# A change to a kernel

A Trainium2 kernel in raw Bass. Each change is traced through the code before it is run; then its result is given, and at the end why.

## The inputs

From the reference program:

~~~python
kernel_name = 'mk_early_fusion_d1_tok_img768_r4_32cb4b'
~~~

The reference program's inputs, by name, type and shape:

~~~text
x: float32 [64, 3, 224, 224]
txt: float32 [64, 32, 192]
L0_tok_W: float32 [192, 768]
L0_tok_b: float32 [192]
L0_tok_class_token: float32 [1, 192]
L0_tok_pos_embed: float32 [197, 192]
L0_attn_Wq: float32 [192, 768]
L0_attn_Wk: float32 [192, 768]
L0_attn_Wv: float32 [192, 384]
L0_attn_Wg: float32 [192, 384]
L0_attn_Wo: float32 [384, 192]
L0_attn_gn_weight: float32 [384]
L0_attn_gn_bias: float32 [384]
L0_ffn_gate_w: float32 [8, 192]
L0_ffn_gate_b: float32 [8]
L0_ffn_W1: float32 [8, 192, 192]
L0_ffn_B1: float32 [8, 192]
L0_ffn_W3: float32 [8, 192, 192]
L0_ffn_B3: float32 [8, 192]
L0_ffn_W2: float32 [8, 96, 192]
L0_ffn_B2: float32 [8, 192]
L0_ffn_Ws1: float32 [192, 192]
L0_ffn_Bs1: float32 [192]
L0_ffn_Ws3: float32 [192, 192]
L0_ffn_Bs3: float32 [192]
L0_ffn_Ws2: float32 [96, 192]
L0_ffn_Bs2: float32 [192]
~~~

## The kernel

This version passes the check below. Parts that the changes do not touch are left out, as marked.

~~~python
from contextlib import ExitStack
import concourse.bass as bass
from concourse import mybir
P = 128
F32 = mybir.dt.float32
F32R = mybir.dt.float32r
ALU = mybir.AluOpType
ACT = mybir.ActivationFunctionType
AX_X = mybir.AxisListType.X
IMAGES = 64
PAIRS = IMAGES // 2
D = 192
DB = D - P
PATCHES = 196
PDIM = 768
PCH = PDIM // P
TXT = 32
T = PATCHES + 1 + TXT
TT = 2 * T
SECOND = T - P
CH = 4
IMG_ROWS1 = P - TXT
H = 6
DQK = 128
DV = 64
HV = H * DV
HVC = HV // P
SC = T + (T - P)
E = 8
G = 4
I = 96
E1 = E + 1
HID = E1 * I
FC = -(-HID // P)
# ... lines 35 to 39 left out
LO_ROW = 32
W_V = 2 * H * DQK
W_G = W_V + HV
# ... lines 43 to 57 stand in the diff
    ctx = ExitStack()
    with ctx:
        def sb(name, shape, dt=F32):
            return ctx.enter_context(nc.sbuf_tensor(name, shape, dt))
        def sem(name):
            return ctx.enter_context(nc.semaphore(name))
# ... lines 64 to 70 stand in the diff
        b_13 = sb("b_13", [P, FC, 4])
        ident = sb("ident", [P, P])
        heads64 = sb("heads64", [P, P])
        rot_tab = sb("rot_tab", [P, 4, T])
        mask = sb("mask", [P, H, SC])
        sel = sb("sel", [P, FC, P], F32R)
# ... lines 77 to 89 stand in the diff
        hid2 = sb("hid2", [P, CH, D])
        outp = sb("outp", [P, CH, D])
# ... lines 92 to 95 left out
        mv2 = sb("mv2", [P, CH, 2])
        rstd2 = sb("rstd2", [P, CH])
# ... lines 98 to 107 stand in the diff
        prob = sb("prob", [P, 2, SC])
        rbn = sb("rbn", [P, 2 * HVC, 6])
        rmv = sb("rmv", [P, 2 * HVC, 2])
# ... lines 111 to 124 stand in the diff
            return qk[:, 4 * c, :]
        def gate(c):
            return qk[:, 4 * c + 1, :]
        psA = ctx.enter_context(nc.psum_tensor("psA", [P, 4, 512], F32))
        psF = ctx.enter_context(nc.psum_tensor("psF", [P, 4, 512], F32))
# ... lines 130 to 133 left out
        s_zero = sem("s_zero")
        s_set = sem("s_set")
        s_sel = sem("s_sel")
# ... lines 137 to 143 left out
        s_x1T = sem("s_x1T")
        s_x1hi = sem("s_x1hi")
# ... lines 146 to 152 left out
        s_gproj = sem("s_gproj")
# ... lines 154 to 166 left out
        s_res = sem("s_res")
        s_ln2 = sem("s_ln2")
        s_rstd2 = sem("s_rstd2")
        s_norm2 = sem("s_norm2")
        s_x2T = sem("s_x2T")
# ... lines 172 to 177 stand in the diff
        s_combhi = sem("s_combhi")
        s_comblo = sem("s_comblo")
        s_spread = sem("s_spread")
        s_weight = sem("s_weight")
        s_up = sem("s_up")
        s_up1 = sem("s_up1")
        s_prod = sem("s_prod")
# ... lines 185 to 187 left out
        s_glu = sem("s_glu")
        s_exout = sem("s_exout")
        s_down = sem("s_down")
        s_out = sem("s_out")
        s_store = sem("s_store")
        QKV = 2 * H + CH
        LN_OPS = 2 * CH + 1
        GN_OPS = 16
# ... lines 196 to 202 stand in the diff
            return not isinstance(p, int) or p > 0
        def body(steps, p):
            ahead = not isinstance(p, int) or p < PAIRS - 1
            def do(name, *args):
                if name in steps:
                    steps[name](*args)
            def ex(name, *args):
                if later(p):
                    do(name, p - 1, *args)
            def nxt(name):
# ... lines 213 to 247 stand in the diff
                    steps[name](0)
            body(steps, 0)
            body(steps, 1)
# ... lines 251 to 259 stand in the diff
        @block.sync
        def _(sp):
            n = [0]
            def const(dst, src):
                n[0] += 1
                sp.dma_start(dst, src).then_inc(s_const, 16)
            for i in range(2 * len(PIECES)):
                lo, hi = PIECES[i // 2]
# ... lines 268 to 299 left out
            def load(p):
                if later(p):
                    sp.wait_ge(s_tok, nth(1, p, -1))
                else:
                    sp.wait_ge(s_zero, 1)
                sp.dma_start(patch[:, :, 1:1 + PATCHES], a["patches"][bass.ds(p, 1), :, :, :].rearrange(
                    "a p c t -> (a p) c t")).then_inc(s_patch, 16)
            def embed_text(p):
                if later(p):
                    sp.wait_ge(s_hid2, nth(2, p, -1))
# ... lines 310 to 329 stand in the diff
            def project(p, n):
                if n < 2 * H:
                    pool.wait_ge(s_swap, 2 * nth(2 * H, p, n))
                    s = swap[:, n % 2, :].rearrange("p (b t) -> p b t", b=2)
                    k = 2 * (n % 2) + 1
                    nc.gpsimd.tensor_tensor(s, s, rot_tab[:, k:k + 1, :].to_broadcast([P, 2, T]),
# ... lines 336 to 340 left out
            def attn_scale(p):
                for c in range(HVC):
                    pool.wait_ge(s_scaled, nth(2 * HVC, p, 2 * c + 1))
# ... lines 344 to 362 stand in the diff
                lo, hi = PIECES[i // 2]
                dst = (wA_hi if i % 2 == 0 else wB_hi)[:, lo:hi]
                act.wait_ge(s_stage[i % 2], (16 if i % 2 == 0 else 32) * (i // 2 + 1))
# ... lines 366 to 372 stand in the diff
                if later(p):
                    act.wait_ge(s_gproj, nth(HVC, p, -1))
# ... lines 375 to 380 stand in the diff
                if n < 2 * H:
                    if n >= 2 or later(p):
                        act.wait_ge(s_rot, nth(2 * H, p, n - 2))
                    nc.scalar.activation(swap[0:64, n % 2, :], bank[64:P, 0:TT], ACT.Copy).then_inc(s_swap, 1)
                    nc.scalar.activation(swap[64:P, n % 2, :], bank[0:64, 0:TT], ACT.Copy).then_inc(s_swap, 1)
                else:
                    if n == 2 * H and later(p):
                        act.wait_ge(s_pv, nth(2 * H, p, -1))
                    nc.scalar.activation(val[:, n - 2 * H, :], bank[:, 0:HV], ACT.Copy).then_inc(s_val, 1)
            def mix(p, h):
                if h % 2 == 1:
                    c = h // 2
                    act.wait_ge(s_pv, nth(2 * H, p, 2 * h + 1))
                    nc.scalar.activation(ret(c), psA[:, 3 - c % 2, 0:TT], ACT.Copy).then_inc(s_ret, 1)
            def attn_gate(p):
                for c in range(HVC):
                    act.wait_ge(s_gproj, nth(HVC, p, c))
                    nc.scalar.activation(gate(c), psA[:, c, 0:TT], ACT.Tanh, scale=0.5).then_inc(s_tanh, 1)
            def split2(p):
# ... lines 400 to 409 stand in the diff
            def combine(p):
# ... lines 411 to 440 stand in the diff
                dve.wait_ge(s_whi, i + 1)
                if i % 2 == 0:
# ... lines 443 to 449 stand in the diff
            nc.vector.tensor_tensor(embed[:, 0, :], embed[:, 0, :], hid[:, 0, :], ALU.add).then_inc(s_set, 1)
            nc.vector.tensor_tensor(embed[0:IMG_ROWS1, 1, :], embed[0:IMG_ROWS1, 1, :], hid[0:IMG_ROWS1, 1, :],
                                    ALU.add).then_inc(s_set, 1)
# ... lines 453 to 459 stand in the diff
                dve.wait_ge(s_tok, nth(1, p, 0))
                nc.vector.tensor_tensor(hid4[:, :, 0, :], psA[:, 0:2, 0:D],
                                        embed[:, 0:1, :].to_broadcast([P, 2, D]), ALU.add).then_inc(s_hid, 1)
                nc.vector.tensor_tensor(hid4[0:IMG_ROWS1, :, 1, :], psA[0:IMG_ROWS1, 0:2, D:2 * D],
                                        embed[0:IMG_ROWS1, 1:2, :].to_broadcast([IMG_ROWS1, 2, D]),
                                        ALU.add).then_inc(s_hid, 1)
            def layer_norm(p, src, bn, mv, rstd, s_stat, s_rstd, s_done):
# ... lines 467 to 473 left out
                nc.vector.tensor_tensor(rstd[:, :], mv[:, :, 1], rstd[:, :], ALU.add).then_inc(s_stat, 1)
                dve.wait_ge(s_rstd, nth(1, p, 0))
                for c in range(CH):
                    nc.vector.tensor_scalar(normed[:, c, :], src[:, c, :], mv[:, c, 0:1], rstd[:, c:c + 1],
                                            ALU.subtract, ALU.mult).then_inc(s_done, 1)
# ... lines 479 to 511 stand in the diff
                        dve.wait_ge(s_wo, nth(2, p, -1))
                    k = 2 * (n % 2)
                    nc.vector.tensor_tensor(qk[:, n, :].rearrange("p (b t) -> p b t", b=2),
# ... lines 515 to 522 stand in the diff
                    dve.wait_ge(s_score, nth(2 * H, p, n))
                    if h > 0 or later(p):
                        dve.wait_ge(s_pv, nth(2 * H, p, n - 2))
                    nc.vector.tensor_tensor(prob[:, b, :], psA[:, b, 0:SC], mask[:, h, :], ALU.mult).then_inc(s_prob, 1)
            def mix(p, h):
# ... lines 528 to 532 left out
            def group_norm(p):
# ... lines 534 to 540 left out
                for i in range(2 * HVC):
                    last = nc.vector.bn_aggr(rmv[:, i, :], rbn[:, i, :])
# ... lines 543 to 557 left out
            def attn_scale(p):
# ... lines 559 to 581 left out
            def route(p):
# ... lines 583 to 589 left out
                def rank(values, n, ties, out):
# ... lines 591 to 594 left out
                    b_ = cmp_b[:, 0:CH * n * n]
# ... lines 596 to 598 left out
                    link(nc.vector.tensor_tensor(b4, other, own, ALU.is_equal))
                    link(nc.vector.tensor_tensor(by_row(b_, n * n), by_row(b_, n * n),
# ... lines 601 to 608 stand in the diff
                dve.wait_ge(s_exp, nth(1, p, 0))
                link(nc.vector.reduce_sum(few[:, 1, 0:CH], by_row(lg[:, 1, :], E), axis=AX_X))
                link(nc.vector.reciprocal(few[:, 2, 0:CH], few[:, 1, 0:CH]))
                link(nc.vector.tensor_tensor(by_row(lg[:, 2, :], E), by_row(lg[:, 1, :], E),
                                             few[:, 2, 0:CH, None].to_broadcast([P, CH, E]), ALU.mult))
                link(nc.vector.tensor_tensor(by_row(lg[:, 3, :], E), by_row(lg[:, 2, :], E),
# ... lines 615 to 621 left out
                rank(lg[:, 4, :], E, tie_e[:, :], lg[:, 0, :])
                if later(p):
                    dve.wait_ge(s_combT, nth(1, p, -1))
                nc.vector.scalar_tensor_tensor(comb[:, :, 0:E], by_row(lg[:, 0, :], E), 2.0, by_row(lg[:, 2, :], E),
                                               ALU.is_lt, ALU.mult).then_inc(s_top, 1)
# ... lines 627 to 648 stand in the diff
                dve.wait_ge(s_prod, nth(2 * FC, p, 2 * c + 1))
# ... lines 650 to 696 stand in the diff
                    pe.wait_ge(s_hid2, nth(2, p, -1))
                for b in range(2):
                    for k in range(2):
                        m, t0 = (P, 0) if k == 0 else (IMG_ROWS1, SECOND)
                        for c in range(PCH):
                            last = nc.tensor.matmul(psA[0:m, b, k * D:(k + 1) * D], patch[:, 2 * c + b, t0:t0 + m],
                                                    w_tok[:, c, :], start=(c == 0), stop=(c == PCH - 1))
                last.then_inc(s_tok, 1)
            def to_columns(bankA, bankB, s_done):
                for c in range(CH):
                    t = slice(row_col(c), row_col(c) + P)
                    last = nc.tensor.transpose(bankA[:, t], normed[:, c, 0:P], ident[:, :])
                last.then_inc(s_done, 1)
                for c in range(CH):
                    t = slice(row_col(c), row_col(c) + P)
                    last = nc.tensor.transpose(bankB[0:DB, t], normed[:, c, P:D], ident[:, :])
                last.then_inc(s_done, 1)
# ... lines 714 to 719 left out
            def project(p, n):
                bank = psA[:, n % 4, :]
# ... lines 722 to 724 left out
                elif n >= 4:
                    pe.wait_ge(s_swap, 2 * nth(2 * H, p, n - 4))
                    pe.wait_ge(s_cos, nth(2 * H, p, n - 4))
# ... lines 728 to 736 stand in the diff
                for b in range(2):
                    if h == 0:
                        pe.wait_ge(s_val, nth(CH, p, b))
                    else:
                        pe.wait_ge(s_prob, nth(2 * H, p, 2 * h - 2 + b))
                    t0 = b * T
# ... lines 743 to 746 left out
            def mix(p, h):
                c = h // 2
                bank = psA[:, 3 - c % 2, :]
                rows = slice(64 * (h % 2), 64 * (h % 2) + 64)
# ... lines 751 to 762 left out
            def group_norm(p):
                pe.wait_ge(s_ret, nth(HVC, p, HVC - 1))
                pe.wait_ge(s_gn, nth(GN_OPS, p, 8))
                nc.tensor.matmul(psA[:, 3, 0:4 * HVC], heads64[:, :], rmv[:, :, :].rearrange("p i s -> p (i s)"),
                                 start=True, stop=True).then_inc(s_gnsum, 1)
            def attn_gate(p):
# ... lines 769 to 775 stand in the diff
                    for k in range(2):
                        t0 = row_col(2 * b + k)
                        for c in range(HVC):
                            last = nc.tensor.matmul(psA[:, b, k * D:(k + 1) * D], ret(c)[:, t0:t0 + P], w_o[:, c, :],
                                                    start=(c == 0), stop=(c == HVC - 1))
                    last.then_inc(s_wo, 1)
# ... lines 782 to 839 stand in the diff
    pos = np.arange(T, dtype=np.float32)
    inv_freq = np.float32(1.0) / np.float32(10000.0) ** (np.arange(half, dtype=np.float32) / np.float32(half))
    angles = (inv_freq[:, None] * pos[None, :]).astype(np.float32).astype(np.float64)
    zeta = (np.arange(half, dtype=np.float64) + half) / DQK
    rot = np.zeros((P, 4, T), np.float32)
# ... lines 845 to 859 left out
    sel = np.zeros((P, FC * P), np.float32)
# ... lines 861 to 867 left out
def kernel(x, txt, L0_tok_W, L0_tok_b, L0_tok_class_token, L0_tok_pos_embed, L0_attn_Wq, L0_attn_Wk, L0_attn_Wv,
# ... lines 869 to 875 left out
    def f(v):
        return np.asarray(v)
    def experts(w, ws):
        return np.concatenate([f(w), f(ws)[None]]).transpose(1, 0, 2).reshape(D, HID, 2)
# ... lines 880 to 892 stand in the diff
    ps = 16
    patches = f(x).reshape(PAIRS, 2, 3, n, ps, n, ps).transpose(0, 2, 4, 6, 1, 3, 5)
    patches = patches.reshape(PAIRS, PCH, P, 2, PATCHES).transpose(0, 2, 1, 3, 4).reshape(PAIRS, P, PCH * 2, PATCHES)
# ... lines 896 to 918 left out
~~~

## The check

Each version is built for the chip and then run in the instruction-level simulator with its race detector on. The run must end, and the outputs must be finite and agree with the reference within bounds. A version can fail by a data race, a semaphore race, a deadlock, NaN or inf, wrong values, a read of memory that it has not written, or a refusal by the build. The simulator fills memory that was never written with NaN and refuses most reads of bytes that still belong to an earlier tile. The race detector takes semaphore waits and drains, with what follows from them, as order. Queue order serves between TensorE's matmuls and transposes, except in the row-tile case below; on another engine it does not order a compute instruction's write after an earlier compute instruction's read, whatever the distance. It also counts as data races, when nothing orders them, two engines on one PSUM bank and 32-partition quadrant, reads included; two matmuls from different row tiles of one tiling mode into one bank and quadrant; and two Pool instructions in which different Q7 cores both read or both write the same 16 partitions, the cores being counted from each operand's start partition. A wait on an engine's compute instruction covers its earlier compute instructions. Most reads of SBUF or PSUM bytes last written under another tensor's name are refused, padding included.

## Change 1, to the kernel above

~~~diff
--- before.py
+++ after.py
@@ -43,15 +43,20 @@
 W_F = W_G + HV
 def ffn_rows(c):
     return P if c < FC - 1 else LAST
-SPLIT = W_F + 4 * P
-W_R = SPLIT
-W_UP = SPLIT + E
-def ffn_col(c, part):
-    base = W_F if c == 0 else W_UP + (c - 1) * 4 * P
-    return base + part * ffn_rows(c)
-WCOLS = W_UP + 4 * (HID - P)
-UPC = WCOLS - W_UP
-PIECES = [(0, W_UP // 2), (W_UP // 2, W_UP), (W_UP, W_UP + UPC // 2), (W_UP + UPC // 2, WCOLS)]
+W_R = W_F
+W_UP = W_R + E
+WCOLS = W_UP + 4 * HID
+FFC = WCOLS - W_F
+PIECES = ([(i * W_F // 2, (i + 1) * W_F // 2) for i in range(2)]
+          + [(W_F + i * 1156, min(W_F + (i + 1) * 1156, WCOLS)) for i in range(3)])
+PIECE = max(b - a for a, b in PIECES)
+def up_col(c, part):
+    return W_UP + c * 4 * P + part * ffn_rows(c)
+ROUND = ([("logits",)] + [("up", 0, part) for part in range(4)] + [("route",)] + [("up", 1, part) for part in range(4)]
+         + [("combine",), ("spread", 0), ("spread", 1)]
+         + [x for c in range(2, FC) for x in [("up", c, part) for part in range(4)] + [("spread", c)]])
+def bank_of(*item):
+    return ROUND.index(item) % 4
 def row_col(c):
     return (c // 2) * T + (c % 2) * SECOND
 def fusion_kernel(nc, a):
@@ -64,7 +69,7 @@
         wA_hi = sb("wA_hi", [P, WCOLS], F32R)
         wA_lo = sb("wA_lo", [P, WCOLS], F32R)
         wB_hi = sb("wB_hi", [P, WCOLS], F32R)
-        wB_lo = sb("wB_lo", [P, UPC], F32R)
+        wB_lo = sb("wB_lo", [P, FFC], F32R)
         w_tok = sb("w_tok", [P, PCH, D])
         w_o = sb("w_o", [P, HVC, D])
         w_2 = sb("w_2", [P, FC, D])
@@ -77,13 +82,13 @@
         tie_g = sb("tie_g", [P, G * G])
         tie_e = sb("tie_e", [P, E * E])
         embed = sb("embed", [P, 2, D])
-        b_2f = sb("b_2f", [LO_ROW + E1, D])
         b_2hi = sb("b_2hi", [LO_ROW + E1, D], F32R)
         b_2lo = sb("b_2lo", [LO_ROW + E1, D], F32R)
         gate_b = sb("gate_b", [P, E])
         gn_w = sb("gn_w", [P, HVC])
         gn_b = sb("gn_b", [P, HVC])
         neg_half = sb("neg_half", [P, 2 * H])
+        zeros = sb("zeros", [P, 1, 1])
         patch = sb("patch", [P, PCH * 2, 1 + PATCHES])
         hid = sb("hid", [P, CH, D])
         normed = sb("normed", [P, CH, D])
@@ -98,10 +103,11 @@
         x1A_hi = sb("x1A_hi", [P, TT], F32R)
         x1A_lo = sb("x1A_lo", [P, TT], F32R)
         x1B = sb("x1B", [P, TT], F32R)
+        x1B_z = sb("x1B_z", [P, TT], F32R)
         x2A_hi = sb("x2A_hi", [P, TT], F32R)
         x2A_lo = sb("x2A_lo", [P, TT], F32R)
         x2B = sb("x2B", [P, TT], F32R)
-        x2B_up = sb("x2B_up", [P, TT], F32R)
+        x2B_z = sb("x2B_z", [P, TT], F32R)
         swap = sb("swap", [P, 2, TT])
         qk = sb("qk", [P, 2 * H, TT])
         val = sb("val", [P, CH, HV])
@@ -111,14 +117,15 @@
         gn = sb("gn", [P, 8, 2 * HVC])
         lg = sb("lg", [P, 5, CH * E])
         few = sb("few", [P, 6, CH * G])
-        cmp_a = sb("cmp_a", [P, CH * E * E])
-        cmp_b = sb("cmp_b", [P, CH * E * E])
+        flat = prob[:, :, :].rearrange("p b s -> p (b s)")
+        cmp_a, cmp_b = flat[:, 0:CH * E * E], flat[:, CH * E * E:2 * CH * E * E]
         comb = sb("comb", [P, CH, E1])
         combR = sb("combR", [64, TT], F32R)
         gT = sb("gT", [P, FC, TT])
         glu = sb("glu", [P, 2, 2, TT])
         th = sb("th", [P, TT])
-        stage = [gT[:, :, :].rearrange("p c t -> p (c t)")[:, i * (UPC // 2):(i + 1) * (UPC // 2)] for i in range(2)]
+        stage = [gT[:, :, :].rearrange("p c t -> p (c t)")[:, i * PIECE:(i + 1) * PIECE] for i in range(2)]
+        b_2f = prob[0:LO_ROW + E1, 0, 0:D]
         sel_in = qk[:, 0:2, :].rearrange("p a t -> p (a t)")[:, 0:FC * P]
         GN_IN, GN_MEAN, GN_SQ, GN_RSTD, GN_SCALE, GN_T, GN_SHIFT = range(7)
         def ret(c):
@@ -172,6 +179,8 @@
         s_x2hi = sem("s_x2hi")
         s_x2lo = sem("s_x2lo")
         s_logit = sem("s_logit")
+        s_lgcol = sem("s_lgcol")
+        s_lgrow = sem("s_lgrow")
         s_top = sem("s_top")
         s_exp = sem("s_exp")
         s_combT = sem("s_combT")
@@ -196,7 +205,7 @@
         TOP_OPS = 20
         CONSTS = 21
         SET_B2 = 1
-        SET_ALL = 7
+        SET_ALL = 10
         def nth(per_pair, p, k):
             return per_pair * p + (k + 1)
         def later(p):
@@ -213,35 +222,76 @@
                 if ahead:
                     do(name, p + 1)
             nxt("load")
-            ex("norm2")
-            for n in range(QKV):
-                do("project", p, n)
-                if n == 2:
-                    ex("split2")
-                if n == 4:
-                    ex("route")
-                if n == 8:
-                    ex("combine")
-                if n >= 9:
-                    ex("spread", n - 9)
-            for h in range(H + 1):
-                if h < H:
-                    do("score", p, h)
-                if h < 4:
-                    ex("expert", h)
-                if h > 0:
-                    do("mix", p, h - 1)
+            ex("logits")
+            ex("up", 0)
+            do("project", p, 0)
+            ex("act", 0)
+            do("project", p, 1)
+            ex("route")
+            ex("tanh", 0)
+            ex("glu", 0)
+            do("project", p, 2)
+            do("project", p, 3)
+            ex("up", 1)
+            do("project", p, 4)
+            ex("act", 1)
+            ex("tanh", 1)
+            do("project", p, 5)
+            ex("glu", 1)
+            ex("combine")
+            do("project", p, 6)
+            ex("spread", 0)
+            ex("spread", 1)
+            ex("weigh", 0)
+            ex("weigh", 1)
+            ex("residual")
+            for c, first, end in ((2, 7, 10), (3, 10, 13)):
+                do("project", p, first)
+                ex("up", c)
+                do("project", p, first + 1)
+                ex("act", c)
+                ex("spread", c)
+                ex("tanh", c)
+                do("project", p, first + 2)
+                ex("glu", c)
+                ex("weigh", c)
+            do("project", p, 13)
+            do("score", p, 0)
+            do("project", p, 14)
+            do("project", p, 15)
+            do("score", p, 1)
+            do("mix", p, 0)
+            for c, h in ((4, 2), (5, 4)):
+                ex("up", c)
+                do("score", p, h)
+                ex("act", c)
+                ex("spread", c)
+                ex("tanh", c)
+                do("mix", p, h - 1)
+                do("score", p, h + 1)
+                ex("glu", c)
+                ex("weigh", c)
+                do("mix", p, h)
+            do("mix", p, H - 1)
             do("group_norm", p)
             do("attn_gate", p)
-            ex("expert", 4)
+            ex("up", 6)
             do("attn_scale", p)
+            ex("act", 6)
+            ex("spread", 6)
+            ex("tanh", 6)
             do("attn_out", p)
+            ex("glu", 6)
+            ex("weigh", 6)
+            ex("down", 0)
             nxt("embed")
-            ex("expert", 5)
+            do("norm2", p)
+            ex("finish", 0)
+            do("split2", p)
             nxt("norm1")
-            ex("expert", 6)
+            ex("down", 1)
+            ex("finish", 1)
             nxt("split1")
-            ex("down")
         def program(eng, steps):
             for name in ("load", "embed", "norm1", "split1"):
                 if name in steps:
@@ -251,9 +301,11 @@
             with eng.Fori(2, PAIRS - 1) as p:
                 body(steps, p)
             body(steps, PAIRS - 1)
-            for name, args in ([("norm2", ()), ("split2", ()), ("route", ()), ("combine", ())]
-                               + [("spread", (c,)) for c in range(FC)]
-                               + [("expert", (c,)) for c in range(FC)] + [("down", ())]):
+            for name, *args in ([("logits",), ("up", 0), ("act", 0), ("route",), ("tanh", 0),
+                                 ("glu", 0), ("up", 1), ("act", 1), ("tanh", 1),
+                                 ("glu", 1), ("combine",), ("spread", 0), ("spread", 1), ("weigh", 0), ("weigh", 1), ("residual",)]
+                                + [(s, c) for c in range(2, FC) for s in ("up", "act", "spread", "tanh", "glu", "weigh")]
+                                + [(s, b) for b in range(2) for s in ("down", "finish")]):
                 if name in steps:
                     steps[name](PAIRS - 1, *args)
         block = ctx.enter_context(nc.Block())
@@ -310,20 +362,20 @@
                 for b in range(2):
                     sp.dma_start(hid[IMG_ROWS1:P, 2 * b + 1, :], a["txt"][bass.ds(p * 2 + b, 1), :, :].rearrange(
                         "b t d -> (b t) d")).then_inc(s_txt, 16)
-            def down(p):
-                for b in range(2):
-                    sp.wait_ge(s_out, nth(2, p, b))
-                    img = a["out"][bass.ds(p * 2 + b, 1), :, :].rearrange("a t d -> (a t) d")
-                    sp.dma_start(img[0:P, :], outp[:, 2 * b, :]).then_inc(s_store, 16)
-                    sp.dma_start(img[P:T, :], outp[P - SECOND:P, 2 * b + 1, :]).then_inc(s_store, 16)
-            program(sp, {"load": load, "embed": embed_text, "down": down})
+            def finish(p, b):
+                sp.wait_ge(s_out, nth(2, p, b))
+                img = a["out"][bass.ds(p * 2 + b, 1), :, :].rearrange("a t d -> (a t) d")
+                sp.dma_start(img[0:P, :], outp[:, 2 * b, :]).then_inc(s_store, 16)
+                sp.dma_start(img[P:T, :], outp[P - SECOND:P, 2 * b + 1, :]).then_inc(s_store, 16)
+            program(sp, {"load": load, "embed": embed_text, "finish": finish})
             sp.wait_ge(s_store, 64 * PAIRS)
         @block.gpsimd
         def _(pool):
             nc.gpsimd.memset(patch[:, :, 0:1], 0.0).then_inc(s_zero, 1)
             nc.gpsimd.memset(comb[:, :, E:E1], 1.0).then_inc(s_zero, 1)
             nc.gpsimd.memset(neg_half[:, :], -0.5).then_inc(s_zero, 1)
-            pool.wait_ge(s_zero, 3)
+            nc.gpsimd.memset(zeros[:, :, :], 0.0).then_inc(s_zero, 1)
+            pool.wait_ge(s_zero, 4)
             def norm1(p):
                 pool.wait_ge(s_ln1, nth(LN_OPS, p, LN_OPS - 1))
                 nc.gpsimd.tensor_tensor(rstd1[:, :], rstd1[:, :], neg_half[:, 0:CH], ALU.pow).then_inc(s_rstd1, 1)
@@ -344,19 +396,21 @@
                     pool.wait_ge(s_gate, nth(HVC, p, c))
                     nc.gpsimd.tensor_tensor(ret(c), ret(c), gate(c), ALU.mult).then_inc(s_gated, 1)
             def norm2(p):
-                if later(p):
-                    pool.wait_ge(s_store, 64 * nth(1, p, -1))
                 pool.wait_ge(s_ln2, nth(LN_OPS, p, LN_OPS - 1))
                 nc.gpsimd.tensor_tensor(rstd2[:, :], rstd2[:, :], neg_half[:, 0:CH], ALU.pow).then_inc(s_rstd2, 1)
-                nc.gpsimd.tensor_copy(outp[:, :, :], hid2[:, :, :]).then_inc(s_res, 1)
-            def expert(p, c):
+            def residual(p):
+                if later(p):
+                    pool.wait_ge(s_store, 64 * nth(1, p, -1))
+                nc.gpsimd.tensor_tensor(outp[:, :, :], hid2[:, :, :], zeros[:, :, :].to_broadcast([P, CH, D]),
+                                        ALU.add).then_inc(s_res, 1)
+            def weigh(p, c):
                 r = ffn_rows(c)
                 pool.wait_ge(s_glu, nth(FC, p, c))
                 pool.wait_ge(s_weight, nth(FC, p, c))
                 nc.gpsimd.tensor_tensor(gT[0:r, c, :], gT[0:r, c, :], glu[0:r, c % 2, 1, :],
                                         ALU.mult).then_inc(s_exout, 1)
             program(pool, {"norm1": norm1, "project": project, "group_norm": group_norm,
-                           "attn_scale": attn_scale, "norm2": norm2, "expert": expert})
+                           "attn_scale": attn_scale, "norm2": norm2, "residual": residual, "weigh": weigh})
         @block.scalar
         def _(act):
             for i in range(2 * len(PIECES)):
@@ -366,7 +420,7 @@
                 nc.scalar.activation(dst, stage[i % 2][:, 0:hi - lo], ACT.Copy).then_inc(s_whi, 1)
             act.wait_ge(s_const, 16 * CONSTS)
             act.wait_ge(s_set, SET_B2)
-            nc.scalar.activation(b_2hi[:, :], b_2f[:, :], ACT.Copy).then_inc(s_sel, 1)
+            nc.scalar.activation(b_2hi[:, :], b_2f, ACT.Copy).then_inc(s_sel, 1)
             nc.scalar.activation(sel[:, :, :].rearrange("p c r -> p (c r)"), sel_in, ACT.Copy).then_inc(s_sel, 1)
             def split1(p):
                 act.wait_ge(s_x1T, nth(2, p, 0))
@@ -375,6 +429,7 @@
                 nc.scalar.activation(x1A_hi[:, :], psA[:, 2, 0:TT], ACT.Copy).then_inc(s_x1hi, 1)
                 act.wait_ge(s_x1T, nth(2, p, 1))
                 nc.scalar.activation(x1B[0:DB, :], psA[0:DB, 3, 0:TT], ACT.Copy).then_inc(s_x1hi, 1)
+                nc.scalar.activation(x1B_z[0:DB, :], psA[0:DB, 3, 0:TT], ACT.Copy).then_inc(s_x1hi, 1)
             def project(p, n):
                 bank = psA[:, n % 4, :]
                 act.wait_ge(s_proj, nth(QKV, p, n))
@@ -400,10 +455,15 @@
                 act.wait_ge(s_x2T, nth(2, p, 0))
                 if later(p):
                     act.wait_ge(s_up, nth(4 * FC, p, -1))
-                nc.scalar.activation(x2A_hi[:, :], psF[:, 0, 0:TT], ACT.Copy).then_inc(s_x2hi, 1)
+                nc.scalar.activation(x2A_hi[:, :], psF[:, 2, 0:TT], ACT.Copy).then_inc(s_x2hi, 1)
                 act.wait_ge(s_x2T, nth(2, p, 1))
-                nc.scalar.activation(x2B[0:DB, :], psF[0:DB, 1, 0:TT], ACT.Copy).then_inc(s_x2hi, 1)
-                nc.scalar.activation(x2B_up[DB:P, :], psF[0:DB, 1, 0:TT], ACT.Copy).then_inc(s_x2hi, 1)
+                nc.scalar.activation(x2B[0:DB, :], psF[0:DB, 3, 0:TT], ACT.Copy).then_inc(s_x2hi, 1)
+                nc.scalar.activation(x2B_z[DB:P, :], psF[0:DB, 3, 0:TT], ACT.Copy).then_inc(s_x2hi, 1)
+            def logits(p):
+                act.wait_ge(s_logit, nth(1, p, 0))
+                if later(p):
+                    act.wait_ge(s_glu, nth(FC, p, -1))
+                nc.scalar.activation(th[0:E, :], psF[0:E, bank_of("logits"), 0:TT], ACT.Copy).then_inc(s_lgcol, 1)
             def route(p):
                 act.wait_ge(s_top, nth(TOP_OPS, p, 1))
                 nc.scalar.activation(lg[:, 1, :], lg[:, 0, :], ACT.Exp).then_inc(s_exp, 1)
@@ -411,30 +471,35 @@
                 act.wait_ge(s_combT, nth(1, p, 0))
                 if later(p):
                     act.wait_ge(s_down, nth(2, p, -1))
-                nc.scalar.activation(combR[0:E1, :], psF[0:E1, 3, 0:TT], ACT.Copy).then_inc(s_combhi, 1)
+                nc.scalar.activation(combR[0:E1, :], psF[0:E1, bank_of("combine"), 0:TT], ACT.Copy).then_inc(s_combhi, 1)
             def spread(p, c):
                 r = ffn_rows(c)
                 act.wait_ge(s_spread, nth(FC, p, c))
-                nc.scalar.activation(gT[0:r, c, :], psF[0:r, c % 4, 0:TT], ACT.Copy).then_inc(s_weight, 1)
-            def expert(p, c):
+                nc.scalar.activation(gT[0:r, c, :], psF[0:r, bank_of("spread", c), 0:TT], ACT.Copy).then_inc(s_weight, 1)
+            def act_(p, c):
                 r = ffn_rows(c)
                 if c >= 2 or later(p):
                     act.wait_ge(s_exout, nth(FC, p, c - 2))
                 for part in range(2):
                     act.wait_ge(s_up, nth(4 * FC, p, 4 * c + part))
-                    nc.scalar.activation(glu[0:r, c % 2, part, :], psF[0:r, part, 0:TT], ACT.Identity,
+                    nc.scalar.activation(glu[0:r, c % 2, part, :], psF[0:r, bank_of("up", c, part), 0:TT], ACT.Identity,
                                          bias=b_13[0:r, c, part:part + 1]).then_inc(s_up1, 1)
+            def tanh(p, c):
+                r = ffn_rows(c)
+                if c == 0:
+                    act.wait_ge(s_lgrow, nth(1, p, 0))
                 act.wait_ge(s_clip, nth(2 * FC, p, 2 * c))
                 if c >= 1 or later(p):
                     act.wait_ge(s_glu, nth(FC, p, c - 1))
                 nc.scalar.activation(th[0:r, :], glu[0:r, c % 2, 0, :], ACT.Tanh, scale=ALPHA / 2).then_inc(s_sig, 1)
             program(act, {"split1": split1, "project": project, "mix": mix, "attn_gate": attn_gate,
-                          "split2": split2, "route": route, "combine": combine, "spread": spread,
-                          "expert": expert})
+                          "split2": split2, "logits": logits, "route": route, "combine": combine,
+                          "spread": spread, "act": act_, "tanh": tanh})
         @block.vector
         def _(dve):
-            nc.vector.memset(b_2f[:, :], 0.0).then_inc(s_set, 1)
-            nc.vector.memset(combR[:, :].bitcast(mybir.dt.uint32), 0).then_inc(s_set, 1)
+            nc.vector.memset(b_2f, 0.0).then_inc(s_set, 1)
+            for rows in (combR[:, :], x1B_z[DB:P, :], x2B_z[0:DB, :], wB_lo[0:DB, W_F:FFC]):
+                nc.vector.memset(rows.bitcast(mybir.dt.uint32), 0).then_inc(s_set, 1)
             for i in range(2 * len(PIECES)):
                 lo, hi = PIECES[i // 2]
                 st = stage[i % 2][:, 0:hi - lo]
@@ -443,7 +508,7 @@
                     nc.vector.tensor_tensor(wA_lo[:, lo:hi], st, wA_hi[:, lo:hi].bitcast(F32),
                                             ALU.subtract).then_inc(s_wlo, 1)
                 else:
-                    r, off = (0, 0) if hi <= W_UP else (DB, W_UP)
+                    r, off = (0, 0) if hi <= W_F else (DB, W_F)
                     nc.vector.tensor_tensor(wB_lo[r:r + DB, lo - off:hi - off], st[r:r + DB, :],
                                             wB_hi[r:r + DB, lo:hi].bitcast(F32), ALU.subtract).then_inc(s_wlo, 1)
             dve.wait_ge(s_const, 16 * CONSTS)
@@ -453,7 +518,7 @@
             nc.vector.tensor_scalar(gn_w[:, :], gn[:, GN_IN, 0:HVC], 0.5, None, ALU.mult).then_inc(s_set, 1)
             nc.vector.tensor_scalar(gn_b[:, :], gn[:, GN_IN, HVC:2 * HVC], 0.5, None, ALU.mult).then_inc(s_set, 1)
             dve.wait_ge(s_sel, 1)
-            nc.vector.tensor_tensor(b_2lo[:, :], b_2f[:, :], b_2hi[:, :].bitcast(F32), ALU.subtract).then_inc(s_set, 1)
+            nc.vector.tensor_tensor(b_2lo[:, :], b_2f, b_2hi[:, :].bitcast(F32), ALU.subtract).then_inc(s_set, 1)
             dve.wait_ge(s_set, SET_ALL)
             hid4 = hid[:, :, :].rearrange("p (b k) d -> p b k d", k=2)
             def embed_image(p):
@@ -479,33 +544,34 @@
             def norm1(p):
                 dve.wait_ge(s_hid, nth(2, p, 1))
                 dve.wait_ge(s_txt, 32 * nth(1, p, 0))
-                if not isinstance(p, int) or p > 1:
-                    dve.wait_ge(s_x2T, nth(2, p - 2, 1))
+                if later(p):
+                    dve.wait_ge(s_x2T, nth(2, p, -1))
                 layer_norm(p, hid, bn1, mv1, rstd1, s_ln1, s_rstd1, s_norm1)
             def norm2(p):
-                if not isinstance(p, int) or p < PAIRS - 1:
-                    dve.wait_ge(s_x1T, nth(2, p + 1, 1))
+                dve.wait_ge(s_x1T, nth(2, p, 1))
                 dve.wait_ge(s_hid2, nth(2, p, 1))
                 layer_norm(p, hid2, bn2, mv2, rstd2, s_ln2, s_rstd2, s_norm2)
             def split1(p):
-                dve.wait_ge(s_x1hi, nth(2, p, 0))
+                dve.wait_ge(s_x1hi, nth(3, p, 0))
                 nc.vector.tensor_tensor(x1A_lo[:, :], psA[:, 2, 0:TT], x1A_hi[:, :].bitcast(F32),
                                         ALU.subtract).then_inc(s_x1lo, 1)
-                dve.wait_ge(s_x1hi, nth(2, p, 1))
+                dve.wait_ge(s_x1hi, nth(3, p, 2))
                 nc.vector.tensor_tensor(x1B[DB:P, :], psA[0:DB, 3, 0:TT], x1B[0:DB, :].bitcast(F32),
                                         ALU.subtract).then_inc(s_x1lo, 1)
             def split2(p):
                 dve.wait_ge(s_x2hi, nth(3, p, 0))
-                nc.vector.tensor_tensor(x2A_lo[:, :], psF[:, 0, 0:TT], x2A_hi[:, :].bitcast(F32),
+                nc.vector.tensor_tensor(x2A_lo[:, :], psF[:, 2, 0:TT], x2A_hi[:, :].bitcast(F32),
                                         ALU.subtract).then_inc(s_x2lo, 1)
                 dve.wait_ge(s_x2hi, nth(3, p, 2))
-                nc.vector.tensor_tensor(x2B[DB:P, :], psF[0:DB, 1, 0:TT], x2B[0:DB, :].bitcast(F32),
+                nc.vector.tensor_tensor(x2B[DB:P, :], psF[0:DB, 3, 0:TT], x2B[0:DB, :].bitcast(F32),
                                         ALU.subtract).then_inc(s_x2lo, 1)
             def add_sin(p, n):
                 dve.wait_ge(s_cos, nth(2 * H, p, n))
                 dve.wait_ge(s_sin, nth(2 * H, p, n))
                 nc.vector.tensor_tensor(qk[:, n, :], qk[:, n, :], swap[:, n % 2, :], ALU.add).then_inc(s_rot, 1)
             def project(p, n):
+                if 1 <= n <= 2 * H:
+                    add_sin(p, n - 1)
                 if n < 2 * H:
                     dve.wait_ge(s_swap, 2 * nth(2 * H, p, n))
                     if n == 0 and later(p):
@@ -515,8 +581,6 @@
                                             psA[:, n % 4, 0:TT].rearrange("p (b t) -> p b t", b=2),
                                             rot_tab[:, k:k + 1, :].to_broadcast([P, 2, T]),
                                             ALU.mult).then_inc(s_cos, 1)
-                if 1 <= n <= 2 * H:
-                    add_sin(p, n - 1)
             def score(p, h):
                 for b in range(2):
                     n = 2 * h + b
@@ -601,8 +665,8 @@
                                                  ties[:, None, :].to_broadcast([P, CH, n * n]), ALU.mult))
                     link(nc.vector.tensor_tensor(a_, a_, b_, ALU.add))
                     link(nc.vector.reduce_sum(out, a_.rearrange("p (i j) -> p i j", j=n), axis=AX_X))
-                logits = psF[:, 2, 0:CH * E]
-                dve.wait_ge(s_logit, nth(1, p, 0))
+                logits = psF[:, bank_of("route"), 0:CH * E]
+                dve.wait_ge(s_lgrow, nth(1, p, 0))
                 link(nc.vector.reduce_max(few[:, 0, 0:CH], by_row(logits, E), axis=AX_X))
                 link(nc.vector.tensor_tensor(by_row(lg[:, 0, :], E), by_row(logits, E),
                                              few[:, 0, 0:CH, None].to_broadcast([P, CH, E]), ALU.subtract))
@@ -627,22 +691,23 @@
                 assert k[0] + 1 == TOP_OPS, k[0]
             def combine(p):
                 dve.wait_ge(s_combhi, nth(1, p, 0))
-                nc.vector.tensor_tensor(combR[LO_ROW:LO_ROW + E1, :], psF[0:E1, 3, 0:TT],
+                nc.vector.tensor_tensor(combR[LO_ROW:LO_ROW + E1, :], psF[0:E1, bank_of("combine"), 0:TT],
                                         combR[0:E1, :].bitcast(F32), ALU.subtract).then_inc(s_comblo, 1)
-            def expert_glu(p, c):
+            def glu_(p, c):
                 r = ffn_rows(c)
                 odd = glu[0:r, c % 2, 1, :]
                 dve.wait_ge(s_sig, nth(FC, p, c))
                 dve.wait_ge(s_lin, nth(FC, p, c))
                 nc.vector.scalar_tensor_tensor(odd, th[0:r, :], 1.0, odd, ALU.add, ALU.mult).then_inc(s_glu, 1)
-            def expert(p, c):
+            def act_(p, c):
                 r = ffn_rows(c)
                 even, odd = glu[0:r, c % 2, 0, :], glu[0:r, c % 2, 1, :]
                 for part in range(2):
                     x = glu[0:r, c % 2, part, :]
                     dve.wait_ge(s_up, nth(4 * FC, p, 4 * c + 2 + part))
                     dve.wait_ge(s_up1, nth(2 * FC, p, 2 * c + part))
-                    nc.vector.scalar_tensor_tensor(x, psF[0:r, 2 + part, 0:TT], b_13[0:r, c, 2 + part:3 + part], x,
+                    nc.vector.scalar_tensor_tensor(x, psF[0:r, bank_of("up", c, 2 + part), 0:TT],
+                                                   b_13[0:r, c, 2 + part:3 + part], x,
                                                    ALU.add, ALU.mult).then_inc(s_prod, 1)
                 dve.wait_ge(s_prod, nth(2 * FC, p, 2 * c))
                 nc.vector.tensor_scalar(even, even, LIMIT, None, ALU.min).then_inc(s_clip, 1)
@@ -650,47 +715,40 @@
                 nc.vector.tensor_scalar(odd, odd, LIMIT, -LIMIT, ALU.min, ALU.max).then_inc(s_clip, 1)
                 dve.wait_ge(s_clip, nth(2 * FC, p, 2 * c + 1))
                 nc.vector.scalar_tensor_tensor(odd, odd, 1.0, even, ALU.add, ALU.mult).then_inc(s_lin, 1)
-                expert_glu(p, c)
-            def down(p):
-                for b in range(2):
-                    dve.wait_ge(s_down, nth(2, p, b))
-                    if b == 0:
-                        dve.wait_ge(s_res, nth(1, p, 0))
-                    rows = outp[:, 2 * b:2 * b + 2, :]
-                    nc.vector.tensor_tensor(rows, psF[:, b, 0:2 * D].rearrange("p (k d) -> p k d", k=2), rows,
-                                            ALU.add).then_inc(s_out, 1)
+            def finish(p, b):
+                dve.wait_ge(s_down, nth(2, p, b))
+                if b == 0:
+                    dve.wait_ge(s_res, nth(1, p, 0))
+                rows = outp[:, 2 * b:2 * b + 2, :]
+                nc.vector.tensor_tensor(rows, psF[:, b, 0:2 * D].rearrange("p (k d) -> p k d", k=2), rows,
+                                        ALU.add).then_inc(s_out, 1)
             program(dve, {"embed": embed_image, "norm1": norm1, "split1": split1, "project": project,
                           "score": score, "mix": mix, "group_norm": group_norm, "attn_gate": attn_gate,
                           "attn_scale": attn_scale, "attn_out": attn_out, "norm2": norm2, "split2": split2,
-                          "route": route, "combine": combine, "expert": expert, "down": down})
+                          "route": route, "combine": combine, "act": act_, "glu": glu_, "finish": finish})
         @block.tensor
         def _(pe):
             pe.wait_ge(s_const, 16 * CONSTS)
-            pe.wait_ge(s_zero, 3)
+            pe.wait_ge(s_zero, 4)
             pe.wait_ge(s_wlo, 2 * len(PIECES))
             pe.wait_ge(s_set, SET_ALL)
             pe.wait_ge(s_sel, 2)
-            def low_b(w0, w1):
-                if w0 < W_UP:
-                    return wB_lo[0:DB, w0:w1], slice(0, DB)
-                return wB_lo[DB:P, w0 - W_UP:w1 - W_UP], slice(DB, P)
-            def weights_by_tokens(out, w0, m, xA_hi, xA_lo, xB, xB_up):
+            def weights_by_tokens(out, w0, m, xA_hi, xA_lo, xB, xB_z):
                 w = slice(w0, w0 + m)
-                wlo, rows = low_b(w0, w0 + m)
-                xlo = (xB if rows.start == 0 else xB_up)[rows, :]
+                lo = slice(w0, w0 + m) if w0 < W_F else slice(w0 - W_F, w0 - W_F + m)
                 nc.tensor.matmul(out, wA_hi[:, w], xA_hi[:, :], start=True, stop=False)
                 nc.tensor.matmul(out, wA_lo[:, w], xA_hi[:, :], start=False, stop=False)
                 nc.tensor.matmul(out, wA_hi[:, w], xA_lo[:, :], start=False, stop=False)
                 nc.tensor.matmul(out, wB_hi[:, w], xB[:, :], start=False, stop=False)
-                return nc.tensor.matmul(out, wlo, xlo, start=False, stop=True)
-            def tokens_by_weights(out, c, w0, m, xA_hi, xA_lo, xB):
+                return nc.tensor.matmul(out, wB_lo[:, lo], xB_z[:, :], start=False, stop=True)
+            def tokens_by_weights(out, c, w0, m, xA_hi, xA_lo, xB, xB_z):
                 w = slice(w0, w0 + m)
                 t = slice(row_col(c), row_col(c) + P)
                 nc.tensor.matmul(out, xA_hi[:, t], wA_hi[:, w], start=True, stop=False)
                 nc.tensor.matmul(out, xA_hi[:, t], wA_lo[:, w], start=False, stop=False)
                 nc.tensor.matmul(out, xA_lo[:, t], wA_hi[:, w], start=False, stop=False)
                 nc.tensor.matmul(out, xB[:, t], wB_hi[:, w], start=False, stop=False)
-                return nc.tensor.matmul(out, xB[0:DB, t], wB_lo[0:DB, w], start=False, stop=True)
+                return nc.tensor.matmul(out, xB_z[:, t], wB_lo[:, w], start=False, stop=True)
             def embed_(p):
                 pe.wait_ge(s_patch, 16 * nth(1, p, 0))
                 if later(p):
@@ -728,9 +786,9 @@
                 if n < 2 * H:
                     head, k = n // 2, n % 2
                     w0 = k * H * DQK + head * DQK
-                    last = weights_by_tokens(bank[:, 0:TT], w0, P, x1A_hi, x1A_lo, x1B, None)
+                    last = weights_by_tokens(bank[:, 0:TT], w0, P, x1A_hi, x1A_lo, x1B, x1B_z)
                 else:
-                    last = tokens_by_weights(bank[:, 0:HV], n - 2 * H, W_V, HV, x1A_hi, x1A_lo, x1B)
+                    last = tokens_by_weights(bank[:, 0:HV], n - 2 * H, W_V, HV, x1A_hi, x1A_lo, x1B, x1B_z)
                 last.then_inc(s_proj, 1)
             def score(p, h):
                 pe.wait_ge(s_rot, nth(2 * H, p, 2 * h + 1))
@@ -769,7 +827,7 @@
                 for c in range(HVC):
                     if c < 2:
                         pe.wait_ge(s_prob, nth(2 * H, p, 2 * H - 2 + c))
-                    weights_by_tokens(psA[:, c, 0:TT], W_G + c * P, P, x1A_hi, x1A_lo, x1B, None).then_inc(s_gproj, 1)
+                    weights_by_tokens(psA[:, c, 0:TT], W_G + c * P, P, x1A_hi, x1A_lo, x1B, x1B_z).then_inc(s_gproj, 1)
             def attn_out(p):
                 pe.wait_ge(s_gated, nth(HVC, p, HVC - 1))
                 for b in range(2):
@@ -782,58 +840,83 @@
             def split2(p):
                 pe.wait_ge(s_norm2, nth(CH, p, CH - 1))
                 if later(p):
-                    pe.wait_ge(s_out, nth(2, p, -1))
-                to_columns(psF[:, 0, :], psF[:, 1, :], s_x2T)
+                    pe.wait_ge(s_exout, nth(FC, p, -1))
+                to_columns(psF[:, 2, :], psF[:, 3, :], s_x2T)
+            def bank_for(p, *item):
+                i = ROUND.index(item)
+                if i < 2:
+                    if later(p):
+                        pe.wait_ge(s_out, nth(2, p, -2 + i))
+                elif i == 2:
+                    pe.wait_ge(s_x2lo, nth(2, p, 0))
+                elif i == 3:
+                    pe.wait_ge(s_x2lo, nth(2, p, 1))
+                else:
+                    kind, *at = ROUND[i - 4]
+                    if kind == "logits":
+                        pe.wait_ge(s_lgcol, nth(1, p, 0))
+                    elif kind == "route":
+                        pe.wait_ge(s_top, nth(TOP_OPS, p, 1))
+                    elif kind == "combine":
+                        pe.wait_ge(s_comblo, nth(1, p, 0))
+                    elif kind == "spread":
+                        pe.wait_ge(s_weight, nth(FC, p, at[0]))
+                    elif at[1] < 2:
+                        pe.wait_ge(s_up1, nth(2 * FC, p, 2 * at[0] + at[1]))
+                    else:
+                        pe.wait_ge(s_prod, nth(2 * FC, p, 2 * at[0] + at[1] - 2))
+                return psF[:, i % 4, :]
+            def logits(p):
+                pe.wait_ge(s_x2lo, nth(2, p, 1))
+                bank = bank_for(p, "logits")
+                weights_by_tokens(bank[0:E, 0:TT], W_R, E, x2A_hi, x2A_lo, x2B, x2B_z).then_inc(s_logit, 1)
             def route(p):
-                pe.wait_ge(s_x2lo, nth(2, p, 1))
+                bank = bank_for(p, "route")
+                pe.wait_ge(s_lgcol, nth(1, p, 0))
                 for c in range(CH):
-                    last = tokens_by_weights(psF[:, 2, c * E:(c + 1) * E], c, W_R, E, x2A_hi, x2A_lo, x2B)
-                last.then_inc(s_logit, 1)
+                    last = nc.tensor.matmul(bank[:, c * E:(c + 1) * E], th[0:E, row_col(c):row_col(c) + P],
+                                            ident[0:E, 0:E], start=True, stop=True)
+                last.then_inc(s_lgrow, 1)
             def combine(p):
+                bank = bank_for(p, "combine")
                 pe.wait_ge(s_top, nth(TOP_OPS, p, TOP_OPS - 1))
                 for c in range(CH):
-                    last = nc.tensor.transpose(psF[0:E1, 3, row_col(c):row_col(c) + P], comb[:, c, :], ident[:, :])
+                    last = nc.tensor.transpose(bank[0:E1, row_col(c):row_col(c) + P], comb[:, c, :], ident[:, :])
                 last.then_inc(s_combT, 1)
             def spread(p, c):
                 r = ffn_rows(c)
+                bank = bank_for(p, "spread", c)
                 if c == 0:
                     pe.wait_ge(s_comblo, nth(1, p, 0))
-                    pe.wait_ge(s_x2hi, nth(3, p, 2))
-                elif c >= 4:
-                    pe.wait_ge(s_weight, nth(FC, p, c - 4))
-                nc.tensor.matmul(psF[0:r, c % 4, 0:TT], sel[0:LO_ROW + E1, c, 0:r], combR[0:LO_ROW + E1, :],
+                nc.tensor.matmul(bank[0:r, 0:TT], sel[0:LO_ROW + E1, c, 0:r], combR[0:LO_ROW + E1, :],
                                  start=True, stop=True).then_inc(s_spread, 1)
-            def expert(p, c):
+            def up(p, c):
                 r = ffn_rows(c)
                 for part in range(4):
-                    if c == 0:
-                        pe.wait_ge(s_weight, nth(FC, p, FC - 1)) if part == 0 else None
-                    elif part < 2:
-                        pe.wait_ge(s_up1, nth(2 * FC, p, 2 * (c - 1) + part))
-                    else:
-                        pe.wait_ge(s_prod, nth(2 * FC, p, 2 * (c - 1) + part - 2))
-                    weights_by_tokens(psF[0:r, part, 0:TT], ffn_col(c, part), r, x2A_hi, x2A_lo, x2B,
-                                      x2B_up).then_inc(s_up, 1)
-            def down(p):
-                for b in range(2):
-                    pe.wait_ge(s_up1, nth(2 * FC, p, 2 * FC - 2 + b))
-                    for k in range(2):
-                        t0 = row_col(2 * b + k)
-                        out = psF[:, b, k * D:(k + 1) * D]
-                        cw = combR[0:LO_ROW + E1, t0:t0 + P]
-                        nc.tensor.matmul(out, cw, b_2hi[:, :], start=True, stop=False)
-                        nc.tensor.matmul(out, cw, b_2lo[:, :], start=False, stop=False)
-                        for c in range(FC):
-                            r = ffn_rows(c)
-                            if b == 0 and k == 0:
-                                pe.wait_ge(s_exout, nth(FC, p, c))
-                            last = nc.tensor.matmul(out, gT[0:r, c, t0:t0 + P], w_2[0:r, c, :],
-                                                    start=False, stop=(c == FC - 1))
-                    last.then_inc(s_down, 1)
+                    bank = bank_for(p, "up", c, part)
+                    weights_by_tokens(bank[0:r, 0:TT], up_col(c, part), r, x2A_hi, x2A_lo, x2B,
+                                      x2B_z).then_inc(s_up, 1)
+            def down(p, b):
+                for k in range(2):
+                    t0 = row_col(2 * b + k)
+                    out = psF[:, b, k * D:(k + 1) * D]
+                    cw = combR[0:LO_ROW + E1, t0:t0 + P]
+                    if b == 0 and k == 0:
+                        pe.wait_ge(s_weight, nth(FC, p, FC - 1))
+                        pe.wait_ge(s_prod, nth(2 * FC, p, 2 * FC - 1))
+                    nc.tensor.matmul(out, cw, b_2hi[:, :], start=True, stop=False)
+                    nc.tensor.matmul(out, cw, b_2lo[:, :], start=False, stop=False)
+                    for c in range(FC):
+                        r = ffn_rows(c)
+                        if b == 0 and k == 0:
+                            pe.wait_ge(s_exout, nth(FC, p, c))
+                        last = nc.tensor.matmul(out, gT[0:r, c, t0:t0 + P], w_2[0:r, c, :],
+                                                start=False, stop=(c == FC - 1))
+                last.then_inc(s_down, 1)
             program(pe, {"embed": embed_, "split1": split1, "project": project, "score": score, "mix": mix,
                          "group_norm": group_norm, "attn_gate": attn_gate, "attn_out": attn_out,
-                         "split2": split2, "route": route, "combine": combine, "spread": spread,
-                         "expert": expert, "down": down})
+                         "split2": split2, "logits": logits, "route": route, "combine": combine,
+                         "spread": spread, "up": up, "down": down})
 def _tables():
     import numpy as np
     half = DQK // 2
@@ -880,13 +963,11 @@
     up1, up3 = experts(L0_ffn_W1, L0_ffn_Ws1), experts(L0_ffn_W3, L0_ffn_Ws3)
     bias1 = np.concatenate([f(L0_ffn_B1), f(L0_ffn_Bs1)[None]]).reshape(HID, 2)
     bias3 = np.concatenate([f(L0_ffn_B3), f(L0_ffn_Bs3)[None]]).reshape(HID, 2)
-    cols = [f(L0_attn_Wq), f(L0_attn_Wk), f(L0_attn_Wv), f(L0_attn_Wg)]
+    cols = [f(L0_attn_Wq), f(L0_attn_Wk), f(L0_attn_Wv), f(L0_attn_Wg), f(L0_ffn_gate_w).T]
     b_13 = np.zeros((P, FC, 4), np.float32)
     for c in range(FC):
         r = slice(c * P, c * P + ffn_rows(c))
         cols += [up1[:, r, 0], up1[:, r, 1], up3[:, r, 0], up3[:, r, 1]]
-        if c == 0:
-            cols.append(f(L0_ffn_gate_w).T)
         b_13[0:ffn_rows(c), c, 0:2] = bias1[r]
         b_13[0:ffn_rows(c), c, 2:4] = bias3[r]
     n = 14
~~~

### Trace

1. Hunks in order.
- Layout: `W_R = W_F`, five PIECES, ROUND and bank_of for psF.
- Buffers: wB_lo widened to FFC; b_2f, cmp_a and cmp_b become views of prob; zeros, x1B_z and x2B_z are new.
- Semaphores s_lgcol and s_lgrow; SET_ALL 10.
- Body and epilogue are reordered; norm2 and split2 run in the pair's own body.
- sync: finish per b. Pool: zeros, residual, weigh. ACT: third x1hi, split2 on banks 2/3, logits, act_, tanh.
- DVE: more memsets, norm waits, add_sin first, act_, glu_, finish.
- PE: full-height low matmul, bank_for, logits through th, route as identity matmuls, up, down(b).
- Host: gate columns move before the FFN columns.

2. Sizes. H=6, T=229, TT=458, FC=7, HID=864, W_F=2304, W_UP=2312, WCOLS=5768, FFC=3464. PIECES are (0,1152), (1152,2304), (2304,3460), (3460,4616), (4616,5768); PIECE=1156. Two stages need 2312 columns of gT's 3206. up_col(6,3)+96 = 5768. The host column order matches. The DMA lines for the pieces are left out, but the ACT wait scales with i.

3. Does SBUF hold it? Weights 3×23072+13856 = 83072. w_tok to sel: 28592, total 111664. tie to zeros: 3500, total 115164. patch 9456 and four 3072 buffers: 136908. Small norm buffers 288: 137196. Eight x buffers 14656: 151852. swap, qk, val, prob: 34432, total 186284. rbn to comb 1552: 187836. combR, gT, glu, th: 23816, total 211652 bytes. The usable space is about 208 KiB; about 1,200 remain, and rounding every tensor to 32 bytes costs about 500. It fits.

4. Is every row of the low matmul initialised? `nc.tensor.matmul(out, wB_lo[:, lo], xB_z[:, :]` reads 128 rows. Rows 0:64 of wB_lo hold columns 0:2304 from pieces 0 and 1, and the memset fills 2304:3464. Rows 64:128 get columns 0:3464 from pieces 2 to 4 (off = 2304). x1B_z rows 64:128 and x2B_z rows 0:64 are zeroed, so the foreign half contributes zero. PE waits s_set for SET_ALL: memsets 1+4, embed 2, gn 2, b_2lo 1 = 10. Both counts agree.

5. Is x1B_z complete before project? DVE split1 waits `nth(3, p, 2)`, so the second s_x1lo follows all three ACT copies and does not collide on bank 3. The start of PE project is left out; its old operands included x1B rows 64:128, which DVE writes under that last s_x1lo. The rewrite for the next pair sits behind s_gproj of the old one.

6. psF banks. ROUND: logits 0, up0 1-4, route 5, up1 6-9, combine 10, spread0/1 11-12, then five per chunk: up2 13-16, spread2 17, ..., up6 33-36, spread6 37. PE issues in that order in body and epilogue. Index 4 waits s_lgcol; 5 waits up0 part 0 (s_up1); 9 waits s_top's second op, the last reader of route's bank; 14 waits s_comblo; 21 waits s_weight of spread2. Each is the final reader of its bank.

7. Round edges. Indices 36 and 37 use banks 0 and 1; down waits the last s_prod and s_weight, exactly their readers. split2(p) writes banks 2 and 3, left by up6 parts 1 and 2; `pe.wait_ge(s_exout, nth(FC, p, -1))` covers them through s_glu, s_sig and s_clip. Logits waits s_out 2p-1 and up0 part 0 waits 2p; indices 2 and 3 wait s_x2lo, itself behind ACT's x2hi. No bank is shared at these edges.

8. Does ACT overwrite glu slot 0 too soon? act_(p,0) waits `nth(FC, p, c - 2)`, which is chunk 5 of the former pair, while slot 0 was last used by chunk 6. The wait alone is short by one. ACT split2(p) ran earlier and waited s_x2T, which PE issued after s_exout of chunk 6. The gap closes there.

9. th. ACT logits writes th[0:8] after the last s_glu of the former pair; PE reads it after s_lgcol; tanh(0) waits s_lgrow. `th[0:E, ...]` as stationary with ident[0:E, 0:E] gives [128, 8] in fp32, the token-row logits. Row start is 0, as for the other psF matmuls, so no second row tile of one mode appears.

10. prob views. b_2f is zeroed, loaded, and read by ACT (s_sel) and DVE (SET_ALL) before any score. cmp views use 512 of 660 columns. route runs after DVE project(0), whose s_wo wait covers PE's earlier mix reads. Score's later write follows s_combhi, which descends from route's final s_top. The name is prob throughout.

11. hid2 and outp. Pool residual(p-1) reads hid2 in body p; DVE attn_out(p) overwrites it. Its s_res wait, for `nth(1, p, -1)`, stands before that write. Besides, attn_out depends on s_wo, PE waits s_gated, and Pool's gated multiplication is later than residual on Pool. A wait on it covers residual. outp is protected by `64 * nth(1, p, -1)`, four stores per pair.

12. normed alternates norm1(p), norm2(p), norm1(p+1): norm2 waits s_x1T of p and norm1(p+1) waits s_x2T of p. x2 tiles are rewritten only after all s_up of the former pair. combR is guarded by s_down.

13. Deadlock. Each wait should point to an earlier step of the common list. ACT project(n) needs s_rot n-2, made in DVE project(n-1), with add_sin now first. Score 0 needs rot 11, made at project 12, and s_val 0 and 1 from projects 12 and 13. act(2) needs weigh(0), earlier. spread6 needs act(6), earlier. Last body skips nxt; the epilogue supplies the final round and its tuples unpack with `*args`. First trips: p=0 skips the later waits. No backward wait appears.

14. Pool operands: zeros [P,1,1] broadcast, both inputs SBUF, memset before the s_zero 4 wait. Partition starts remain 0, so core numbering is constant. VectorE reads one PSUM input each in act_ and finish.

15. No fault is found. The riskiest access is act_(p,0) on glu slot 0, closed by `pe.wait_ge(s_exout, nth(FC, p, -1))` via s_x2T. Remaining doubt lies in omitted project and group_norm lines and the tight SBUF sum. The forecast is a pass.

Verdict before the run: it passes the check (chance of passing: 79 in 100).

### Result

The version passed the check.

## Why change 1 passed

A near version deadlocked:

~~~text
DeadlockException: Deadlock detected!
simulate(): machine quiescent with 10 timeline(s) still parked — deadlock:
  Core 0: ACT waits for PE, PE waits for ACT.
  The program has branches, so an instruction said to be still to come may never run.
  Core 0: ACT is stuck at I-720 (Activation, kernel.py:472): s_spread (Sem153) is 2 and must be >= 3. PE I-3533 (Matmult, kernel.py:883) would add 1, but PE is stuck at it; 25 more instructions would add to it.
  Core 0: PE is stuck at I-3533 (Matmult, kernel.py:883): s_up1 (Sem156) is 4 and must be >= 5. ACT I-723 (Activation, kernel.py:479) would add 1, but comes 2 instructions after I-720, where ACT is stuck; 51 more instructions would add to it.
[cut]
~~~

From that version to this one (the hunks that bear on the fault; 4 others are left out):

~~~diff
--- before.py
+++ after.py
@@ -248,6 +250,7 @@
                 ex("up", c)
                 do("project", p, first + 1)
+                ex("act", c)
                 ex("spread", c)
-                ex("act", c)
+                ex("tanh", c)
                 do("project", p, first + 2)
                 ex("glu", c)
@@ -262,6 +265,7 @@
                 ex("up", c)
                 do("score", p, h)
+                ex("act", c)
                 ex("spread", c)
-                ex("act", c)
+                ex("tanh", c)
                 do("mix", p, h - 1)
                 do("score", p, h + 1)
@@ -273,7 +277,8 @@
             do("attn_gate", p)
             ex("up", 6)
-            ex("spread", 6)
             do("attn_scale", p)
             ex("act", 6)
+            ex("spread", 6)
+            ex("tanh", 6)
             do("attn_out", p)
             ex("glu", 6)
@@ -297,7 +302,8 @@
                 body(steps, p)
             body(steps, PAIRS - 1)
-            for name, *args in ([("logits",), ("up", 0), ("act", 0), ("glu", 0), ("route",), ("up", 1), ("act", 1),
+            for name, *args in ([("logits",), ("up", 0), ("act", 0), ("route",), ("tanh", 0),
+                                 ("glu", 0), ("up", 1), ("act", 1), ("tanh", 1),
                                  ("glu", 1), ("combine",), ("spread", 0), ("spread", 1), ("weigh", 0), ("weigh", 1), ("residual",)]
-                                + [(s, c) for c in range(2, FC) for s in ("up", "spread", "act", "glu", "weigh")]
+                                + [(s, c) for c in range(2, FC) for s in ("up", "act", "spread", "tanh", "glu", "weigh")]
                                 + [(s, b) for b in range(2) for s in ("down", "finish")]):
                 if name in steps:
~~~

The easiest place to break is the spread for chunks 2 to 6. In `ROUND`, `("up", 2, 0)` is item 13 and `("spread", 2)` is item 17, so both use bank 1. Before the spread matmul, `bank_for` makes PE wait `s_up1` for `nth(2 * FC, p, 2 * at[0] + at[1])`, which is 5 in pair 0. That increment comes from ACT's `act_(p, 2)`.

ACT's own `spread` waits `s_spread`, which that matmul raises. ACT must therefore run `act` before `spread`. The passing body does: `ex("act", c)` stands before `ex("spread", c)`.

The near version had them reversed. Its message shows the resulting cycle: ACT stuck with `s_spread` at 2, needing 3; PE stuck at the matmul that would raise it, with `s_up1` at 4, needing 5; and ACT I-723, which would add that 1, placed after I-720.

The same reversal stood for chunks 4 and 5, for chunk 6 and in the epilogue list. The run stopped before reaching those, so they are not run. Their cycles follow from the code: item 37, `("spread", 6)`, waits on item 33, `("up", 6, 0)`.

The deciding rule is that an engine parked at a wait does not reach its later instructions. The code and the message show it.

On a chip. No chip run of this version is shown, and a pass in the simulator leaves that open.

The trace in hindsight. The forecast was right. Step 13 decided it, with step 6's bank table: "spread6 needs act(6), earlier" is the true constraint. It was written out for chunk 6 only; chunk 2, where the near version stopped, was covered just by "No backward wait appears".

Step 13 is false in "Score 0 needs rot 11": `nth(2 * H, p, 2 * h + 1)` at h = 0 needs rotation index 1, made in DVE `project(p, 2)`. Index 11 belongs to score 5. The order still holds. Step 10's reason does not reach the epilogue, where no `project` runs between the last pair's `mix` and its `route`; there DVE's wait on `s_lgrow`, which PE raises after that `mix`, gives the order.

The risk named last, glu slot 0, was closed correctly. The pass settles, for the checker, the space sum of step 3. Steps 3, 5 and 11 rested partly on left-out lines: small norm buffers, the start of PE `project`, and `attn_out`.

To carry over. When PSUM banks rotate over a list of items shared by several stages, find for each item the reader that frees its bank, and check that the reader's engine issues that read before it waits on the new item's own result.
